# A change to a kernel

A Trainium2 kernel in raw Bass. Each change is traced through the code before it is run; then its result is given, and at the end why.

## The inputs

From the reference program:

~~~python
kernel_name = 'mk_gnn_resnorm_d2_gnn_r8_8c7efd'
~~~

The reference program's inputs, by name, type and shape:

~~~text
x: float32 [6250, 160]
src: int32 [200000]
dst: int32 [200000]
edge_attr_4: float32 [200000, 4]
edge_attr_8: float32 [200000, 8]
node_vec1: float32 [6250, 1]
L0_gnn_W_sc_s: float32 [64, 64]
L0_gnn_W_sc_v: float32 [32, 32]
L0_gnn_W1_s: float32 [64, 64]
L0_gnn_W1_v: float32 [32, 32]
L0_gnn_W2_s: float32 [96, 64]
L0_gnn_W2_v: float32 [96, 32]
L0_gnn_W3: float32 [96, 1]
L0_gnn_fcW1: float32 [8, 64]
L0_gnn_fcW2: float32 [64, 192]
L1_gnn_W1: float32 [64, 64]
L1_gnn_W2: float32 [32, 64]
L1_gnn_W3: float32 [64, 32]
L1_gnn_W4: float32 [32, 32]
L1_gnn_W5: float32 [32, 32]
L1_gnn_Ws: float32 [64, 64]
L1_gnn_Wv: float32 [32, 32]
~~~

## The kernel

This version passes the check below. Parts that the changes do not touch are left out, as marked.

~~~python
from contextlib import ExitStack
import numpy as np
import concourse.bass as bass
from concourse import mybir
ALU = mybir.AluOpType
ACT = mybir.ActivationFunctionType
F32 = mybir.dt.float32
I32 = mybir.dt.int32
AX = mybir.AxisListType
P = 128
NODES, EDGES = 6250, 200000
MUL0, MUL1 = 64, 32
D = MUL0 + 3 * MUL1
NY = 4
RAD, HID = 8, 64
WNUM = 2 * MUL0 + 2 * MUL1
CH = 7
CHUNK = CH * P
NCH = -(-EDGES // CHUNK)
RING = 4
assert NCH % RING == 0
TILES = NCH * CH
EPAD = TILES * P
WIN = P // NY
FRONT = (CH + 1) // 2
SPAN = FRONT * P
G = 7
NT = -(-NODES // P)
NG = NT // G
XT_RING = 3
assert NG * G == NT and NG % XT_RING == 1
LOOPS = NCH // RING
ROW = NY * D
BLOCKS = ROW // P
PIECE = 512
TOTAL_ROWS = (LOOPS - 1) * PIECE
BATCH = 5
EARLY, LATE = 2, (LOOPS - 1) // BATCH - 2
EARLY_NODES = EARLY * BATCH * PIECE // NY
assert TOTAL_ROWS >= (NODES + WIN) * NY
PROD = 2 * D
OUTS = (1 + D, D)
INV3, INV6 = 1 / np.sqrt(3.0), 1 / np.sqrt(6.0)
MIX = 1 / np.sqrt(MUL0 + MUL1)
C1 = np.sqrt(3.0 / (MUL0 + 2 * MUL1))
LIN_S, LIN_V = 1 / np.sqrt(MUL0), 1 / np.sqrt(MUL1)
NEIGHBORS = 10.0
EPS = 1e-5
TURN = 2 * np.pi
TURN_HI = 6.28125
TURN_MID = float(np.float32(TURN - TURN_HI))
TURN_LO = float(TURN - TURN_HI - TURN_MID)
ROUND = 1.5 * 2.0**23
PI_IN = 3.1415925
def load_and_embed(nc, io, keep):
    with ExitStack() as ctx:
        def sb(name, shape, dt=F32):
            return ctx.enter_context(nc.sbuf_tensor(name, shape, dt))
        def sem(name):
            return ctx.enter_context(nc.semaphore(name))
# ... lines 61 to 67 left out
        warm = sb("warm", [P, 1])
        range_rows = sb("range_rows", [NCH // 2, 2, 2], I32)
        least = sb("least", [P, 2, 2 * LOOPS])
        banks = ctx.enter_context(nc.psum_tensor("embed_banks", [P, G, 512], F32))
# ... lines 72 to 92 left out
        def _(sp):
            def load_columns(g):
                h, cols = g % XT_RING, slice(g * (G * P), (g + 1) * (G * P))
                sp.dma_start(xt_a[:, h, :], io["x_t"][0:P, cols]).then_inc(xt_in[h], 16)
                sp.dma_start(xt_b[:, h, :], io["x_t"][P:D, cols]).then_inc(xt_in[h], 16)
            def clear(k):
                rows = keep["total0"][k * (BATCH * PIECE):(k + 1) * (BATCH * PIECE), :]
                sp.dma_start(rows.rearrange("(k p r) f -> p k (r f)", p=P, r=PIECE // P),
                             keep["zeros"][:].unsqueeze(1).broadcast_to([P, BATCH, PIECE // P * D])
                             ).then_inc(keep["early_zeros"], 16)
            sp.dma_start(embed_a[:], io["embed_a"]).then_inc(embed_in, 16)
            sp.dma_start(embed_b[:], io["embed_b"]).then_inc(embed_in, 16)
            load_columns(0)
            sp.dma_start(keep["attr"][:], io["attr"]).then_inc(attr_in, 16)
            load_columns(1)
            load_columns(2)
            for name, place in weights:
                sp.dma_start(place[:], io[name]).then_inc(weights_in, 16)
            for g in range(XT_RING, NG):
                sp.wait_ge(embedded, (g - XT_RING + 1) * G)
                load_columns(g)
            sp.wait_ge(zeros_made, 1)
            clear(0)
            sp.wait_ge(rows_stored, 16 * NG)
            for k in range(1, EARLY):
                clear(k)
        @block.tensor
        def _(pe):
            pe.wait_ge(embed_scaled, 2)
            def embed_group(g, i, h):
                pe.wait_ge(xt_in[h], i * 32 + 32)
                for t in range(G):
                    pe.wait_ge(self_out, g * G + (t + 1))
                    out = banks[:, t, 0:2 * D].rearrange("p (a f) -> p a f", a=2)
                    cols = slice(t * P, t * P + P)
                    pe.matmul(out[:, :, 0:P], xt_a[:, h, cols], embed_a[:], start=True, stop=True)
                    pe.matmul(out[:, :, P:], xt_b[:, h, cols], embed_b[:], start=True, stop=True).then_inc(embedded, 1)
            with pe.Fori(0, NG // XT_RING) as i:
                for h in range(XT_RING):
                    embed_group(i * XT_RING + h, i, h)
            embed_group(NG - 1, NG // XT_RING, 0)
        @block.scalar
        def _(act):
            act.wait_ge(zeros_made, 1)
            nc.scalar.activation(warm[:], keep["zeros"][:, 0:1], ACT.Copy)
            act.wait_ge(attr_in, 16)
            with act.Fori(0, NG) as g:
                for t in range(G):
                    n = g * G + t
                    act.wait_ge(embedded, n + 1)
                    nc.scalar.activation(keep["rows"][:, bass.ds(n, 1), :].rearrange("p t f -> p (t f)"),
                                         banks[:, t, 0:D], ACT.Copy, scale=keep["attr"][:, bass.ds(n, 1)]
                                         ).then_inc(rows_out, 1)
                act.wait_ge(rows_out, g * G + G)
                act.dma_start(keep["src_table"].rearrange("(t p) f -> p t f", p=P)[:, bass.ds(g * G, G), :],
                              keep["rows"][:, bass.ds(g * G, G), :]).then_inc(rows_stored, 16)
            act.wait_ge(rows_stored, 16 * NG)
        @block.vector
        def _(dve):
            nc.vector.memset(keep["zeros"][:], 0.0).then_inc(zeros_made, 1)
            nc.vector.memset(least[:], float(NODES))
            dve.sem_inc(self_out, G)
            dve.wait_ge(embed_in, 32)
            nc.vector.tensor_scalar(embed_a[0:MUL0], embed_a[0:MUL0], float(LIN_S), None, ALU.mult)
            nc.vector.tensor_scalar(embed_a[MUL0:], embed_a[MUL0:], float(LIN_V), None,
                                    ALU.mult).then_inc(embed_scaled, 1)
            nc.vector.tensor_scalar(embed_b[:], embed_b[:], float(LIN_V), None, ALU.mult).then_inc(embed_scaled, 1)
            dve.wait_ge(chunks_in, 16)
            nc.vector.tensor_reduce(range_rows[:, :, 0], dst_chunks[:], AX.X, ALU.min)
            nc.vector.tensor_reduce(range_rows[:, :, 1], dst_chunks[:], AX.X, ALU.max).then_inc(ranges_made, 1)
            dve.wait_ge(attr_in, 16)
            def take_self(groups):
                with dve.Fori(*groups) as g:
                    for t in range(G):
                        n = g * G + t
                        dve.wait_ge(rows_out, n + 1)
                        nc.vector.tensor_scalar(keep["sc"][:, bass.ds(n, 1), :].rearrange("p t f -> p (t f)"),
                                                banks[:, t, D:2 * D], keep["attr"][:, bass.ds(n, 1)], None,
                                                ALU.mult).then_inc(self_out, 1)
            take_self((0, 3))
            dve.wait_ge(ranges_in, 16)
            nc.vector.tensor_copy(keep["first_node"][:], keep["ranges"][:].rearrange("p (c r) -> p c r", r=2)[:, :, 0])
            dve.drain()
            nc.vector.tensor_reduce(least[:, 0, 0:LOOPS], keep["first_node"][:].rearrange("p (l r) -> p l r", r=RING),
                                    AX.X, ALU.min)
            reach, at = 1, 0
            while reach < LOOPS:
                dve.drain()
                nc.vector.tensor_tensor(least[:, 1 - at, 0:LOOPS], least[:, at, 0:LOOPS],
                                        least[:, at, reach:reach + LOOPS], ALU.min)
                reach, at = 2 * reach, 1 - at
            for first, then in ((1 / P, -(P - 1) / (2 * P)), (1.0, ROUND), (1.0, -ROUND)):
                dve.drain()
                nc.vector.tensor_scalar(least[:, at, 0:LOOPS], least[:, at, 0:LOOPS], first, then, ALU.mult, ALU.add)
            dve.drain()
            nc.vector.tensor_copy(keep["ready"][:], least[:, at, 0:LOOPS])
            take_self((3, 5))
            dve.wait_ge(dst_in, 16)
            nc.vector.tensor_copy(keep["dst"][:], dst_int[:])
            dve.wait_ge(weights_in, 16 * len(weights))
            nc.vector.tensor_scalar(keep["fc2"][:], keep["fc2"][:], float(1 / np.sqrt(HID)), None, ALU.mult)
            nc.vector.tensor_tensor(keep["map0"][:], keep["map0"][:],
                                    map0_scale[:].broadcast_to([P, BLOCKS, OUTS[0]]), ALU.mult)
            dve.drain()
            nc.vector.tensor_scalar(keep["map0"][:, :, 0:1], keep["map0"][:, :, 0:1], 0.1, None, ALU.mult)
            take_self((5, NG))
        @block.gpsimd
        def _(pool):
            pool.dma_start(dst_chunks[:], io["dst_chunks"]).then_inc(chunks_in, 16)
            pool.dma_start(keep["src"][:], io["src"]).then_inc(src_in, 16)
            pool.dma_start(dst_int[:], io["dst"]).then_inc(dst_in, 16)
            pool.wait_ge(ranges_made, 1)
            pool.dma_start(keep["range_table"].rearrange("a (p q) -> (a p) q", q=4),
                           range_rows[:].rearrange("p a b -> p (a b)")).then_inc(ranges_stored, 16)
            pool.wait_ge(ranges_stored, 16)
            pool.dma_start(keep["ranges"][:], keep["range_table"].broadcast_to([P, 2 * NCH])).then_inc(ranges_in, 16)
            for part in range(2):
                if part == 0:
                    pool.wait_ge(embedded, 3 * G)
                else:
                    pool.wait_ge(rows_stored, 16 * NG)
                half = slice(part * (TILES // 2), (part + 1) * (TILES // 2))
                pool.dma_start(keep["y"][:, half, :], io["y"][:, half, :]).then_inc(keep["y_in"], 16)
            pool.wait_ge(src_in, 16)
            pool.wait_ge(dst_in, 16)
            pool.wait_ge(ranges_in, 16)
def sum_over_edges(nc, io, keep, layer, result=None):
    weighted = layer == 0
    table = keep["src_table"] if weighted else keep["x1_table"]
    total = keep["total0"] if weighted else keep["total1"]
    width = PROD if weighted else D
    with ExitStack() as ctx:
        def sb(name, shape, dt=F32):
            return ctx.enter_context(nc.sbuf_tensor(f"{name}{layer}", shape, dt))
        def sem(name):
            return ctx.enter_context(nc.semaphore(f"{name}{layer}"))
        def psum(name, shape):
            return ctx.enter_context(nc.psum_tensor(f"{name}{layer}", shape, F32))
# ... lines 231 to 239 left out
        moments = sb("moments", [P, 2])
        norm = sb("norm", [P, 4])
        window = psum("window", [P, 512])
        turn_bank = psum("turn_bank", [P, 512])
        map_bank = psum("map_bank", [P, 512])
        if weighted:
            product = sb("product", [P, 2, CH, PROD])
            radial = sb("radial", [2 * RAD, 2, SPAN])
# ... lines 248 to 259 left out
        chunk_begun = sem("chunk_begun")
        spread_ready = sem("spread_ready")
        window_ready = sem("window_ready")
        window_added = sem("window_added")
        slab_in = sem("slab_in")
        slab_stored = sem("slab_stored")
        all_stored = sem("all_stored")
        late_rows_seen = sem("late_rows_seen")
        totals_complete = sem("totals_complete")
        sums_in = sem("sums_in")
        transposed = sem("transposed")
        turned_out = sem("turned_out")
        mapped = sem("mapped")
        results_out = sem("results_out")
        relus_used = sem("relus_used")
        var_ready = sem("var_ready")
        std_ready = sem("std_ready")
        normed = sem("normed")
        result_stored = sem("result_stored")
        zeros_in_loop = sem("zeros_in_loop")
        next_zeros = sem("next_zeros")
        block = ctx.enter_context(nc.Block())
        node_map = keep["map0"] if weighted else keep["map1"]
        outs = OUTS[layer]
        results = map_bank[:, P:P + outs]
        banks_of = [[0, 1], [4, 5], [6], [2, 3]]
        NB = len(banks_of)
        def node_counter(eng, name):
            counter = eng.alloc_register(f"{name}{layer}")
            eng.reg_mov(counter, 0)
            return counter
        def tile_of(eng, counter):
            return eng.snap(counter, min_val=0, max_val=NT - 1)
        def if_ready(eng, i, counter, work):
            ready = eng.value_load(keep["ready"][0:1, bass.ds(i, 1)])
            tile = tile_of(eng, counter)
            with eng.If(ready > tile):
                work(tile)
                eng.reg_add(counter, counter, 1)
        def if_begun(eng, begun, counter, work):
            first, tile = eng.snap(begun), tile_of(eng, counter)
            with eng.If(first > tile):
                work(tile)
                eng.reg_add(counter, counter, 1)
        def over_rest(eng, counter, *works):
            with eng.Fori(tile_of(eng, counter), NT) as tile:
                for work in works:
                    work(tile)
        def over_chunks(eng, step):
            with eng.Fori(0, NCH // RING - 1) as i:
                for h in range(RING):
                    step(i * RING + h, i, h)
            for h in range(RING):
                step(NCH - RING + h, NCH // RING - 1, h)
        def is_last(c, ahead):
            return isinstance(c, int) and c + ahead >= NCH
        def lap(i, h, ring):
            return i * (RING // ring) + (h // ring + 1)
        def bounds(eng, c, addressed=False):
            known = dict(min_val=0, max_val=NODES - 1) if addressed else {}
            lo = eng.value_load(keep["ranges"][0:1, bass.ds(c * 2, 1)], **known)
            hi = eng.value_load(keep["ranges"][0:1, bass.ds(c * 2 + 1, 1)], **known)
            return lo, hi
        def stage_indices(copy, c, h):
            copy(indices[:, h, :], keep["src"][:, bass.ds(c * CH, CH)]).then_inc(indices_ready, 1)
        @block.gpsimd
        def _(pool):
            def gather(c, h):
                pool.wait_ge(indices_ready, c + 1)
                pool.sem_inc(gathers_begun, 1)
                for k in range(CH):
                    pool.indirect_dma_start(
                        gathered[:, h, k, :], None, table,
                        bass.IndirectOffsetOnAxis(indices[:, h, k:k + 1], axis=0),
                    ).then_inc(rows_in[h], 16)
            for c in range(RING):
                gather(c, c)
            def gather_ahead(c, i, h):
                if is_last(c, RING):
                    return
                if weighted:
                    pool.wait_ge(w_used, (c + 1) * NB)
                else:
                    pool.wait_ge(chunk_begun, c + 2)
                gather(c + RING, h)
            over_chunks(pool, gather_ahead)
        @block.sync
        def _(sp):
            passes = sp.alloc_register(f"sp_passes{layer}")
            sp.reg_mov(passes, 0)
            if weighted:
                sp.wait_ge(keep["early_zeros"], 16 * EARLY)
            sp.dma_start(slab[:], total[0:P, :]).then_inc(slab_stored, 16)
            begun = node_counter(sp, "sp_begun")
            def load_node(tile):
                n = sp.snap(passes)
                sp.wait_ge(slab_stored, n * 16 + 16)
                sp.sem_inc(totals_complete, 1)
                sp.wait_ge(transposed, tile + 1)
                sp.dma_start(sums[:], total[0:NT * P * NY, :].rearrange("(t p d) f -> t p (d f)", p=P, d=NY)[
                    bass.ds(tile, 1)].rearrange("t p f -> p (t f)")).then_inc(sums_in, 16)
            def add_windows(c, early=False):
                lo, hi = bounds(sp, c, addressed=True)
                if early:
                    with sp.If(hi >= EARLY_NODES - WIN):
                        sp.wait_ge(zeros_in_loop, 16 * BATCH * LATE)
                        sp.sem_inc(late_rows_seen, 1)
                with sp.Fori(lo, hi + 1, WIN) as base:
                    n = sp.snap(passes)
                    rows = total[bass.ds(base * NY, P), :]
                    sp.wait_ge(slab_stored, n * 16 + 16)
                    sp.dma_start(slab[:], rows).then_inc(slab_in, 16)
                    sp.wait_ge(window_added, n + 2)
                    sp.dma_start(rows, slab[:]).then_inc(slab_stored, 16)
                    sp.reg_add(passes, passes, 1)
            def loop_step(i, early=False):
                if_ready(sp, i, begun, load_node)
                for h in range(RING):
                    add_windows(i * RING + h, early)
            if weighted:
                with sp.Fori(0, LATE) as i:
                    loop_step(i, early=True)
                sp.wait_ge(zeros_in_loop, 16 * BATCH * LATE)
            with sp.Fori(LATE if weighted else 0, LOOPS) as i:
                loop_step(i)
            over_rest(sp, begun, load_node)
            n = sp.snap(passes)
            sp.wait_ge(slab_stored, n * 16 + 16)
            sp.sem_inc(all_stored, 1)
        @block.tensor
        def _(pe):
            def make_hidden(c, i, h):
                pe.wait_ge(radial_in[h % 2], lap(i, h, 2) * 32)
                if not (isinstance(c, int) and c == 0):
                    pe.wait_ge(hid_active, c)
                pe.matmul(hid_bank[:, 0:SPAN], keep["fc1"][:], radial[:, h % 2, :],
                          start=True, stop=True).then_inc(hid_ready, 1)
# ... lines 397 to 427 left out
            def turn_node(tile):
                pe.wait_ge(sums_in, tile * 16 + 16)
                pe.wait_ge(results_out, tile + 1)
                for k in range(BLOCKS):
                    out = turn_bank[:, k * P:(k + 1) * P] if k < BLOCKS - 1 else map_bank[:, 0:P]
                    mm = pe.transpose(out, sums[:, k * P:(k + 1) * P], keep["identity"][:])
                mm.then_inc(transposed, 1)
            def map_node(tile):
                pe.wait_ge(turned_out, tile + 1)
                for k in range(BLOCKS):
                    mm = pe.matmul(results, turned[:, k * P:(k + 1) * P], node_map[:, k, :],
                                   start=(k == 0), stop=(k == BLOCKS - 1))
                mm.then_inc(mapped, 1)
            begun, done = node_counter(pe, "pe_begun"), node_counter(pe, "pe_done")
            pe.sem_inc(transposed, 1)
            if weighted:
                make_hidden(0, 0, 0)
                make_weights(0)
                make_hidden(1, 0, 1)
            def step(c, i, h):
                if weighted and not is_last(c, 1):
                    make_weights(c + 1)
                if weighted and not is_last(c, 2):
                    make_hidden(c + 2, i, h + 2)
                sum_windows(c, i, h)
                if h == 1:
                    if_ready(pe, i, begun, turn_node)
                if h == 2:
                    if_begun(pe, begun, done, map_node)
# ... lines 457 to 459 left out
        def _(act):
            def turn_out(tile):
                act.wait_ge(transposed, tile + 2)
                nc.scalar.copy(turned[:, 0:512], turn_bank[:])
                nc.scalar.copy(turned[:, 512:], map_bank[:, 0:P]).then_inc(turned_out, 1)
            def take_results(tile):
                act.wait_ge(mapped, tile + 1)
                if weighted:
                    nc.scalar.copy(keep["rows"][:, bass.ds(tile, 1), :].rearrange("p t f -> p (t f)"), results[:, 1:])
                    nc.scalar.copy(keep["angle"][:, bass.ds(tile, 1)], results[:, 0:1]).then_inc(results_out, 1)
                else:
                    act.wait_ge(relus_used, tile + 1)
                    nc.scalar.activation(relus[:], results, ACT.Relu).then_inc(results_out, 1)
            begun, done = node_counter(act, "act_begun"), node_counter(act, "act_done")
            act.sem_inc(results_out, 1)
            if not weighted:
                closed = node_counter(act, "act_closed")
                def close_node(tile):
                    act.wait_ge(var_ready, tile + 1)
                    nc.scalar.activation(norm[:, 1:2], norm[:, 0:1], ACT.Sqrt).then_inc(std_ready, 1)
                    act.wait_ge(normed, tile + 1)
                    act.dma_start(result.rearrange("(t p) f -> p t f", p=P)[:, bass.ds(tile, 1), :],
                                  keep["rows"][:, bass.ds(tile, 1), :]).then_inc(result_stored, 16)
                for c in range(RING):
                    stage_indices(nc.scalar.copy, c, c)
                def stage_ahead(c, i, h):
                    if not is_last(c, RING):
                        act.wait_ge(rows_in[h], lap(i, h, RING) * (16 * CH))
                        stage_indices(nc.scalar.copy, c + RING, h)
                    if h == 1:
                        if_ready(act, i, begun, turn_out)
                    if h == 2:
                        if_begun(act, begun, done, take_results)
                    if h == 3:
                        if_begun(act, begun, closed, close_node)
                over_chunks(act, stage_ahead)
                over_rest(act, begun, turn_out, take_results, close_node)
                act.wait_ge(result_stored, 16 * NT)
                return
            def load_radial(c, h):
                for rows, at, n in ((slice(0, RAD), 0, SPAN), (slice(RAD, 2 * RAD), SPAN, CHUNK - SPAN)):
                    act.dma_start(radial[rows, h % 2, 0:n],
                                  io["radial_t"][:, bass.ds(c * CHUNK + at, n)]).then_inc(radial_in[h % 2], 16)
            act.wait_ge(pad_cleared, 1)
            load_radial(0, 0)
            load_radial(1, 1)
            def activate(c, i, h):
                if not (isinstance(c, int) and c == 0):
                    act.wait_ge(w_ready, c * NB)
                act.wait_ge(hid_ready, c + 1)
                nc.scalar.activation(hidden[:], hid_bank[:, 0:SPAN], ACT.Silu,
                                     scale=float(1 / np.sqrt(RAD))).then_inc(hid_active, 1)
                if not is_last(c, 2):
                    load_radial(c + 2, h)
            def clear(table, at):
                return act.dma_start(table[bass.ds(at, PIECE), :].rearrange("(p r) f -> p (r f)", p=P),
                                     keep["zeros"][:])
            def loop_step(i, late=False):
                for h in range(1, RING + 1):
                    activate(i * RING + h, i, h)
                    if h == 2:
                        clear(keep["total1"], i * PIECE).then_inc(next_zeros, 16)
                    if late:
                        for k in (0, 1) if h == 1 else (h,):
                            clear(total, (i * BATCH + (EARLY * BATCH + k)) * PIECE).then_inc(zeros_in_loop, 16)
                    if h == 3:
                        if_ready(act, i, begun, turn_out)
                    if h == 4:
                        if_begun(act, begun, done, take_results)
            activate(0, 0, 0)
            with act.Fori(0, LATE) as i:
                loop_step(i, late=True)
            with act.Fori(LATE, LOOPS - 1) as i:
                loop_step(i)
            for h in range(1, RING):
                activate(NCH - RING + h, LOOPS - 1, h)
            if_ready(act, LOOPS - 1, begun, turn_out)
            if_begun(act, begun, done, take_results)
            over_rest(act, begun, turn_out, take_results)
            act.wait_ge(next_zeros, 16 * (LOOPS - 1))
        @block.vector
        def _(dve):
            passes = dve.alloc_register(f"dve_passes{layer}")
            dve.reg_mov(passes, 0)
            def weigh(c, i, h):
                slot, half = h % RING, h % 2
                dve.wait_ge(rows_in[slot], lap(i, h, RING) * (16 * CH))
                if not is_last(c, RING):
                    stage_indices(nc.vector.tensor_copy, c + RING, slot)
                for b, tiles in enumerate(banks_of):
                    m, pair = len(tiles), slice(tiles[0], tiles[-1] + 1)
                    dve.wait_ge(w_ready, c * NB + b + 1)
                    w = w_banks[:, b, 0:m * WNUM].rearrange("p (t w) -> p t w", t=m)
                    nc.vector.tensor_tensor(
                        product[:, half, pair, :].rearrange("p t (a f) -> p t a f", a=2)[:, :, :, 0:MUL0],
                        w[:, :, 0:2 * MUL0].rearrange("p t (a f) -> p t a f", a=2),
                        gathered[:, slot, pair, 0:MUL0].unsqueeze(2).broadcast_to([P, m, 2, MUL0]), ALU.mult)
                    for j, k in enumerate(tiles):
                        last = nc.vector.tensor_tensor(
                            product[:, half, k, :].rearrange("p (a f) -> p a f", a=2)[:, :, MUL0:D].rearrange(
                                "p a (c u) -> p a c u", c=3),
                            w[:, j, 2 * MUL0:].rearrange("p (a u) -> p a u", a=2).unsqueeze(2).broadcast_to(
                                [P, 2, 3, MUL1]),
                            gathered[:, slot, k, MUL0:D].rearrange("p (c u) -> p c u", c=3).unsqueeze(1).broadcast_to(
                                [P, 2, 3, MUL1]), ALU.mult)
                    last.then_inc(w_used, 1)
            def make_spread(c):
                dve.drain()
                for k in range(CH):
                    ins = nc.vector.scalar_tensor_tensor(
                        spread[:, k, :].rearrange("p (n d) -> p n d", d=NY),
                        keep["node_of_column"][:].rearrange("p (n d) -> p n d", d=NY),
                        offset[:, k:k + 1],
                        keep["y"][:, bass.ds(c * CH + k, 1), :].broadcast_to([P, WIN, NY]),
                        ALU.is_equal, ALU.mult)
                    if k in (1, CH - 1):
                        ins.then_inc(spread_ready, 1)
            def add_window(n):
                dve.wait_ge(slab_in, n * 16 + 16)
                dve.wait_ge(window_ready, n + 1)
                if not weighted:
                    nc.vector.tensor_tensor(slab[:], window[:, 0:D], slab[:], ALU.add).then_inc(window_added, 1)
                else:
                    nc.vector.scalar_tensor_tensor(slab[:], window[:, 0:D], keep["harmonic_mask"][:, 0:1],
                                                   slab[:], ALU.mult, ALU.add)
                    dve.drain()
                    nc.vector.scalar_tensor_tensor(slab[:], window[:, D:PROD], keep["harmonic_mask"][:, 1:2],
                                                   slab[:], ALU.mult, ALU.add).then_inc(window_added, 1)
                dve.reg_add(passes, passes, 1)
            def sum_windows(c, between):
                nc.vector.tensor_scalar(offset[:], keep["dst"][:, bass.ds(c * CH, CH)],
                                        keep["first_node"][:, bass.ds(c, 1)], None,
                                        ALU.subtract).then_inc(chunk_begun, 1)
                n = dve.snap(passes)
# ... lines 594 to 596 left out
                add_window(n)
                with dve.If(hi - lo >= WIN):
                    with dve.Fori(lo + WIN, hi + 1, WIN):
                        n = dve.snap(passes)
                        nc.vector.tensor_scalar(offset[:], offset[:], float(-WIN), None, ALU.add)
                        make_spread(c)
                        add_window(n)
            if weighted:
                dve.wait_ge(keep["y_in"], 32)
            dve.sem_inc(window_added, 1)
            if weighted:
                nc.vector.memset(radial[:, :, CHUNK - SPAN:], 0.0)
                dve.drain().then_inc(pad_cleared, 1)
                for c in range(RING):
                    stage_indices(nc.vector.tensor_copy, c, c)
                weigh(0, 0, 0)
            def normalise_node(tile):
                row = keep["rows"][:, bass.ds(tile, 1), :].rearrange("p t f -> p (t f)")
                dve.wait_ge(results_out, tile + 2)
                nc.vector.scalar_tensor_tensor(row, row, 2.0, relus[:], ALU.mult, ALU.add).then_inc(relus_used, 1)
                dve.drain()
                nc.vector.bn_stats(stats6[:], row)
                dve.drain()
                nc.vector.bn_aggr(moments[:], stats6[:])
                dve.drain()
                nc.vector.tensor_scalar(norm[:, 0:1], moments[:, 1:2], EPS, None, ALU.add).then_inc(var_ready, 1)
                dve.wait_ge(std_ready, tile + 1)
                nc.vector.reciprocal(norm[:, 2:3], norm[:, 1:2])
                dve.drain()
                nc.vector.scalar_tensor_tensor(norm[:, 3:4], moments[:, 0:1], -1.0, norm[:, 2:3], ALU.mult, ALU.mult)
                dve.drain()
                nc.vector.tensor_scalar(row, row, norm[:, 2:3], norm[:, 3:4], ALU.mult, ALU.add).then_inc(normed, 1)
            def step(c, i, h):
                if weighted and not is_last(c, 1):
                    sum_windows(c, lambda: weigh(c + 1, i, h + 1))
                else:
                    sum_windows(c, lambda: None)
                if not weighted and h == 3:
                    if_ready(dve, i, begun, normalise_node)
            if not weighted:
                begun = node_counter(dve, "dve_begun")
                dve.sem_inc(relus_used, 1)
            over_chunks(dve, step)
            if not weighted:
                over_rest(dve, begun, normalise_node)
def close_layer_0(nc, io, keep):
    with ExitStack() as ctx:
        def sb(name, shape, dt=F32):
            return ctx.enter_context(nc.sbuf_tensor(name, shape, dt))
        def sem(name):
            return ctx.enter_context(nc.semaphore(name))
        x = sb("x_rows", [P, NT, D])
        ang = sb("ang", [P, NT])
        turns = sb("turns", [P, NT])
        below = sb("below", [P, NT])
        angles = sb("angles", [P, 2, NT])
        sines = sb("sines", [P, 2, NT])
        sine_attr = sb("sine_attr", [P, NT])
        stats6 = sb("row_stats6", [P, G, 6])
        stats2 = sb("row_stats2", [P, G, 2])
        stats = sb("row_stats", [P, NT, 2])
        norm = sb("row_norm", [P, 4, NT])
        mid_s = sb("mid_s", [MUL0, ROW])
        mid_v = sb("mid_v", [MUL1, 3, ROW])
        end_s = sb("end_s", [MUL0, MUL0])
        end_v = sb("end_v", [MUL1, MUL1])
        map1_scale = sb("map1_scale", [P, BLOCKS, 4])
        mix_banks = ctx.enter_context(nc.psum_tensor("mix_banks", [P, 2, 512], F32))
        x_in = sem("x_in")
        mids_in = sem("mids_in")
        mixed = sem("mixed")
        angles_ready = sem("angles_ready")
        sines_ready = sem("sines_ready")
        scaled_ready = sem("sine_attr_ready")
        weighted = sem("rows_weighted")
        var_ready = sem("row_var_ready")
        std_ready = sem("row_std_ready")
        shift_ready = sem("shift_ready")
        normed = sem("rows_normed")
        x1_stored = sem("x1_stored")
        block = ctx.enter_context(nc.Block())
        def row(place, n):
            return place[:, bass.ds(n, 1), :].rearrange("p t f -> p (t f)")
        def rows_of(place, g):
            return place[:, bass.ds(g * G, G), :].rearrange("p t f -> p (t f)")
        @block.sync
        def _(sp):
            for at, n in ((0, G), (G, 2 * G), (3 * G, 4 * G)):
                sp.dma_start(x[:, at:at + n, :], io["x"][:, at:at + n, :]).then_inc(x_in, 16)
            for place, name in ((mid_s, "mid_s"), (mid_v, "mid_v"), (end_s, "end_s"), (end_v, "end_v"),
                                (map1_scale, "map1_scale")):
                sp.dma_start(place[:], io[name]).then_inc(mids_in, 16)
            with sp.Fori(0, NG) as g:
                sp.wait_ge(normed, g + 1)
                sp.dma_start(keep["x1_table"].rearrange("(t p) f -> p t f", p=P)[:, bass.ds(g * G, G), :],
                             keep["rows"][:, bass.ds(g * G, G), :]).then_inc(x1_stored, 16)
            sp.wait_ge(x1_stored, 16 * NG)
        @block.tensor
        def _(pe):
            pe.wait_ge(mids_in, 16 * 5)
            for k in range(BLOCKS):
                cols = slice(k * P, (k + 1) * P)
                pe.matmul(mix_banks[:, 0, k * MUL0:(k + 1) * MUL0], mid_s[:, cols], end_s[:], start=True, stop=True)
                for c in range(3):
                    at = (k * 3 + c) * MUL1
                    mm = pe.matmul(mix_banks[:, 1, at:at + MUL1], mid_v[:, c, cols], end_v[:], start=True, stop=True)
            mm.then_inc(mixed, 1)
        @block.scalar
        def _(act):
            act.wait_ge(angles_ready, 1)
            nc.scalar.activation(sines[:], angles[:], ACT.Sin).then_inc(sines_ready, 1)
            nc.scalar.activation(norm[:, 1, 0:1], keep["zeros"][:, 0:1], ACT.Sqrt)
            act.wait_ge(scaled_ready, 1)
            def weigh(g):
                for place, factor in ((keep["rows"], sine_attr[:, :]), (keep["sc"], sines[:, 1, :])):
                    for t in range(G):
                        n = g * G + t
                        ins = nc.scalar.activation(row(place, n), row(place, n), ACT.Copy,
                                                   scale=factor[:, bass.ds(n, 1)])
                    ins.then_inc(weighted, 1)
            def root(g):
                act.wait_ge(var_ready, g + 1)
                at = bass.ds(g * G, G)
                nc.scalar.activation(norm[:, 1, at], norm[:, 0, at], ACT.Sqrt).then_inc(std_ready, 1)
            def normalise(g):
                act.wait_ge(shift_ready, g + 1)
                for t in range(G):
                    n = g * G + t
                    ins = nc.scalar.activation(row(keep["rows"], n), row(keep["rows"], n), ACT.Identity,
                                               bias=norm[:, 3, bass.ds(n, 1)], scale=norm[:, 2, bass.ds(n, 1)])
                ins.then_inc(normed, 1)
            weigh(0)
            with act.Fori(0, NG - 1) as g:
                weigh(g + 1)
                root(g)
                normalise(g)
            root(NG - 1)
            normalise(NG - 1)
        @block.vector
        def _(dve):
            vv = nc.vector
            vv.tensor_tensor(ang[:], keep["angle"][:], keep["attr"][:], ALU.mult)
            dve.drain()
            vv.tensor_scalar(turns[:], ang[:], float(1 / TURN), ROUND, ALU.mult, ALU.add)
            dve.drain()
            vv.tensor_scalar(turns[:], turns[:], -ROUND, None, ALU.add)
            for part in (TURN_HI, TURN_MID, TURN_LO):
                dve.drain()
                vv.scalar_tensor_tensor(ang[:], turns[:], -part, ang[:], ALU.mult, ALU.add)
            dve.drain()
            vv.tensor_scalar(below[:], ang[:], float(np.pi / 2), float(-TURN), ALU.is_gt, ALU.mult)
            vv.tensor_scalar(angles[:, 1, :], ang[:], float(np.pi / 2), None, ALU.add)
            vv.tensor_scalar(angles[:, 0, :], ang[:], PI_IN, -PI_IN, ALU.min, ALU.max)
            dve.drain()
            vv.tensor_tensor(angles[:, 1, :], angles[:, 1, :], below[:], ALU.add)
            dve.drain()
            vv.tensor_scalar(angles[:, 1, :], angles[:, 1, :], PI_IN, -PI_IN, ALU.min,
                             ALU.max).then_inc(angles_ready, 1)
            dve.wait_ge(sines_ready, 1)
            vv.tensor_tensor(sine_attr[:], sines[:, 0, :], keep["attr"][:], ALU.mult).then_inc(scaled_ready, 1)
            dve.wait_ge(x_in, 16 * 3)
            def add(g):
                dve.wait_ge(weighted, g * 2 + 1)
                vv.tensor_tensor(rows_of(keep["rows"], g), rows_of(keep["rows"], g), rows_of(x, g), ALU.add)
                dve.drain()
                dve.wait_ge(weighted, g * 2 + 2)
                vv.tensor_tensor(rows_of(keep["rows"], g), rows_of(keep["rows"], g), rows_of(keep["sc"], g), ALU.add)
            def take_stats(g):
                dve.drain()
                for t in range(G):
                    vv.bn_stats(stats6[:, t, :], row(keep["rows"], g * G + t))
                dve.drain()
                for t in range(G):
                    vv.bn_aggr(stats2[:, t, :], stats6[:, t, :])
                dve.drain()
                at = bass.ds(g * G, G)
                vv.tensor_copy(stats[:, at, :], stats2[:])
                vv.tensor_scalar(norm[:, 0, at], stats2[:, :, 1], EPS, None, ALU.add).then_inc(var_ready, 1)
            def make_shift(g):
                at = bass.ds(g * G, G)
                dve.wait_ge(std_ready, g + 1)
                vv.reciprocal(norm[:, 2, at], norm[:, 1, at])
                dve.drain()
                vv.scalar_tensor_tensor(norm[:, 3, at], stats[:, at, 0], -1.0, norm[:, 2, at],
                                        ALU.mult, ALU.mult).then_inc(shift_ready, 1)
            add(0)
            take_stats(0)
            with dve.Fori(0, NG - 1) as g:
                add(g + 1)
                make_shift(g)
                take_stats(g + 1)
            dve.wait_ge(mixed, 1)
            vv.tensor_tensor(keep["map1"][:, :, 0:MUL0],
                             mix_banks[:, 0, 0:BLOCKS * MUL0].rearrange("p (k f) -> p k f", k=BLOCKS),
                             map1_scale[:, :, 0:1].broadcast_to([P, BLOCKS, MUL0]), ALU.mult)
            vv.tensor_tensor(keep["map1"][:, :, MUL0:].rearrange("p k (c u) -> p k c u", c=3),
                             mix_banks[:, 1, 0:BLOCKS * 3 * MUL1].rearrange("p (k c u) -> p k c u", k=BLOCKS, c=3),
                             map1_scale[:, :, 1:].unsqueeze(3).broadcast_to([P, BLOCKS, 3, MUL1]), ALU.mult)
            make_shift(NG - 1)
def build(nc, io, out):
    with ExitStack() as ctx:
        def sb(name, shape, dt=F32):
            return ctx.enter_context(nc.sbuf_tensor(name, shape, dt))
        keep = {
            "rows": sb("rows", [P, NT, D]),
            "sc": sb("self_rows", [P, NT, D]),
            "angle": sb("angle", [P, NT]),
            "attr": sb("node_attr", [P, NT]),
            "src": sb("edge_src", [P, TILES + CH], I32),
            "dst": sb("edge_dst", [P, TILES]),
            "y": sb("edge_y", [P, TILES, NY]),
            "ranges": sb("ranges", [P, 2 * NCH], I32),
            "first_node": sb("first_node", [P, NCH]),
            "ready": sb("ready", [P, LOOPS], I32),
            "fc1": sb("fc1", [2 * RAD, 2 * HID]),
            "fc2": sb("fc2", [2 * HID, WNUM]),
            "map0": sb("map0", [P, BLOCKS, OUTS[0]]),
            "map1": sb("map1", [P, BLOCKS, OUTS[1]]),
            "node_of_column": sb("node_of_column", [P, P]),
            "identity": sb("identity", [P, P]),
            "harmonic_mask": sb("harmonic_mask", [P, 2]),
            "zeros": sb("zeros", [P, PIECE // P * D]),
            "y_in": ctx.enter_context(nc.semaphore("y_in")),
            "early_zeros": ctx.enter_context(nc.semaphore("early_zeros")),
            "src_table": nc.dram_tensor("src_table", (NT * P, D), F32, kind="Internal").ap(),
            "x1_table": nc.dram_tensor("x1_table", (NT * P, D), F32, kind="Internal").ap(),
            "total0": nc.dram_tensor("total0", (TOTAL_ROWS, D), F32, kind="Internal").ap(),
            "total1": nc.dram_tensor("total1", (TOTAL_ROWS, D), F32, kind="Internal").ap(),
            "range_table": nc.dram_tensor("range_table", (1, 2 * NCH), I32, kind="Internal").ap(),
        }
        load_and_embed(nc, io, keep)
        sum_over_edges(nc, io, keep, 0)
        close_layer_0(nc, io, keep)
        sum_over_edges(nc, io, keep, 1, out)
def kernel(**inputs):
    import numpy as np
    import concourse.bacc as bacc
    from concourse.bass_utils import run_bass_kernel_spmd
    f = {name: np.asarray(a) for name, a in inputs.items()}
    def by_node(a):
        full = np.zeros((NT * P, a.shape[1]), a.dtype)
        full[:NODES] = a
        return np.ascontiguousarray(full.reshape(NT, P, -1).transpose(1, 0, 2))
    def by_edge(a, fill=0):
        full = np.full((EPAD, a.shape[1]), fill, a.dtype)
        full[:EDGES] = a
        return full
    def in_tiles(a):
        return np.ascontiguousarray(a.reshape(TILES, P, -1).transpose(1, 0, 2))
    def by_component(a):
        v = a[:, MUL0:].reshape(len(a), MUL1, 3).transpose(0, 2, 1)
        return np.concatenate([a[:, :MUL0], v.reshape(len(a), 3 * MUL1)], axis=1)
    def scalars(d):
        return slice(d * D, d * D + MUL0)
    def vectors(d, c):
        at = d * D + MUL0 + c * MUL1
        return slice(at, at + MUL1)
    def in_blocks(a):
        return np.ascontiguousarray(a.reshape(BLOCKS, P, -1).transpose(1, 0, 2))
    x, y = by_component(f["x"]), f["edge_attr_4"]
    x_t = np.zeros((D, NT * P), x.dtype)
    x_t[:, :NODES] = x.T
    embed = np.zeros((D, 2, D), x.dtype)
    for a, kind in enumerate(("W1", "W_sc")):
        embed[:MUL0, a, :MUL0] = f[f"L0_gnn_{kind}_s"]
        for c in range(3):
            embed[vectors(0, c), a, vectors(0, c)] = f[f"L0_gnn_{kind}_v"]
    map0 = np.zeros((ROW, OUTS[0]), x.dtype)
    map0_scale = np.full((ROW, 1), MIX / np.sqrt(NEIGHBORS), np.float32)
    mid_s = np.zeros((MUL0, ROW), x.dtype)
    mid_v = np.zeros((MUL1, 3, ROW), x.dtype)
    map1_scale = np.full((ROW, 4), C1 * LIN_V * INV3, np.float32)
    map1_scale[:, 0] = MIX * LIN_S
    map0[scalars(0), 0:1], map0[scalars(0), 1:1 + MUL0] = f["L0_gnn_W3"][:MUL0], f["L0_gnn_W2_s"][:MUL0]
    mid_s[:, scalars(0)] = f["L1_gnn_W1"].T
    for c in range(3):
# ... lines 873 to 883 left out
        for d, comp, sign in ((b, a, 1.0), (a, b, -1.0)):
            mid_v[:, c, vectors(1 + d, comp)] = f["L1_gnn_W5"].T
            map1_scale[vectors(1 + d, comp), 1 + c] = sign * C1 * LIN_V * INV6
    fc1 = np.zeros((2 * RAD, 2 * HID), x.dtype)
    fc1[:RAD, :HID] = fc1[RAD:, HID:] = f["L0_gnn_fcW1"]
    dst = by_edge(f["dst"].astype(np.int32)[:, None], f["dst"][-1])
# ... lines 890 to 914 left out
    io = {name: nc.dram_tensor(f"in_{name}", a.shape, mybir.dt.from_np(a.dtype), kind="ExternalInput").ap()
          for name, a in arrays.items()}
    out = nc.dram_tensor("out_rows", (NT * P, D), F32, kind="ExternalOutput").ap()
    build(nc, io, out)
    run = run_bass_kernel_spmd(nc, [{f"in_{name}": a for name, a in arrays.items()}], core_ids=[0])
    rows = run.results[0]["out_rows"][:NODES]
# ... lines 921 to 923 left out
~~~

## The check

Each version is built for the chip and then run in the instruction-level simulator with its race detector on. The run must end, and the outputs must be finite and agree with the reference within bounds. A version can fail by a data race, a semaphore race, a deadlock, NaN or inf, wrong values, a read of memory that it has not written, or a refusal by the build. The simulator fills memory that was never written with NaN and refuses most reads of bytes that still belong to an earlier tile.

## Change 1, to the kernel above

~~~diff
--- before.py
+++ after.py
@@ -278,6 +278,7 @@
         result_stored = sem("result_stored")
         zeros_in_loop = sem("zeros_in_loop")
         next_zeros = sem("next_zeros")
+        x_in = sem("x_in")
         block = ctx.enter_context(nc.Block())
         node_map = keep["map0"] if weighted else keep["map1"]
         outs = OUTS[layer]
@@ -514,7 +515,10 @@
             def clear(table, at):
                 return act.dma_start(table[bass.ds(at, PIECE), :].rearrange("(p r) f -> p (r f)", p=P),
                                      keep["zeros"][:])
-            def loop_step(i, late=False):
+            def loop_step(i, late=False, group=None):
+                if group is not None:
+                    act.dma_start(keep["x"][:, bass.ds(group * G, G), :],
+                                  io["x"][:, bass.ds(group * G, G), :]).then_inc(x_in, 16)
                 for h in range(1, RING + 1):
                     activate(i * RING + h, i, h)
                     if h == 2:
@@ -529,7 +533,9 @@
             activate(0, 0, 0)
             with act.Fori(0, LATE) as i:
                 loop_step(i, late=True)
-            with act.Fori(LATE, LOOPS - 1) as i:
+            with act.Fori(LATE, LATE + NG) as i:
+                loop_step(i, group=i - LATE)
+            with act.Fori(LATE + NG, LOOPS - 1) as i:
                 loop_step(i)
             for h in range(1, RING):
                 activate(NCH - RING + h, LOOPS - 1, h)
@@ -537,6 +543,7 @@
             if_begun(act, begun, done, take_results)
             over_rest(act, begun, turn_out, take_results)
             act.wait_ge(next_zeros, 16 * (LOOPS - 1))
+            act.wait_ge(x_in, 16 * NG)
         @block.vector
         def _(dve):
             passes = dve.alloc_register(f"dve_passes{layer}")
@@ -645,7 +652,7 @@
             return ctx.enter_context(nc.sbuf_tensor(name, shape, dt))
         def sem(name):
             return ctx.enter_context(nc.semaphore(name))
-        x = sb("x_rows", [P, NT, D])
+        x = keep["x"]
         ang = sb("ang", [P, NT])
         turns = sb("turns", [P, NT])
         below = sb("below", [P, NT])
@@ -661,14 +668,12 @@
         end_s = sb("end_s", [MUL0, MUL0])
         end_v = sb("end_v", [MUL1, MUL1])
         map1_scale = sb("map1_scale", [P, BLOCKS, 4])
+        warm = sb("warm_root", [P, 1])
         mix_banks = ctx.enter_context(nc.psum_tensor("mix_banks", [P, 2, 512], F32))
-        x_in = sem("x_in")
         mids_in = sem("mids_in")
         mixed = sem("mixed")
         angles_ready = sem("angles_ready")
         sines_ready = sem("sines_ready")
-        scaled_ready = sem("sine_attr_ready")
-        weighted = sem("rows_weighted")
         var_ready = sem("row_var_ready")
         std_ready = sem("row_std_ready")
         shift_ready = sem("shift_ready")
@@ -681,8 +686,6 @@
             return place[:, bass.ds(g * G, G), :].rearrange("p t f -> p (t f)")
         @block.sync
         def _(sp):
-            for at, n in ((0, G), (G, 2 * G), (3 * G, 4 * G)):
-                sp.dma_start(x[:, at:at + n, :], io["x"][:, at:at + n, :]).then_inc(x_in, 16)
             for place, name in ((mid_s, "mid_s"), (mid_v, "mid_v"), (end_s, "end_s"), (end_v, "end_v"),
                                 (map1_scale, "map1_scale")):
                 sp.dma_start(place[:], io[name]).then_inc(mids_in, 16)
@@ -705,15 +708,7 @@
         def _(act):
             act.wait_ge(angles_ready, 1)
             nc.scalar.activation(sines[:], angles[:], ACT.Sin).then_inc(sines_ready, 1)
-            nc.scalar.activation(norm[:, 1, 0:1], keep["zeros"][:, 0:1], ACT.Sqrt)
-            act.wait_ge(scaled_ready, 1)
-            def weigh(g):
-                for place, factor in ((keep["rows"], sine_attr[:, :]), (keep["sc"], sines[:, 1, :])):
-                    for t in range(G):
-                        n = g * G + t
-                        ins = nc.scalar.activation(row(place, n), row(place, n), ACT.Copy,
-                                                   scale=factor[:, bass.ds(n, 1)])
-                    ins.then_inc(weighted, 1)
+            nc.scalar.activation(warm[:], keep["zeros"][:, 0:1], ACT.Sqrt)
             def root(g):
                 act.wait_ge(var_ready, g + 1)
                 at = bass.ds(g * G, G)
@@ -725,13 +720,9 @@
                     ins = nc.scalar.activation(row(keep["rows"], n), row(keep["rows"], n), ACT.Identity,
                                                bias=norm[:, 3, bass.ds(n, 1)], scale=norm[:, 2, bass.ds(n, 1)])
                 ins.then_inc(normed, 1)
-            weigh(0)
-            with act.Fori(0, NG - 1) as g:
-                weigh(g + 1)
+            with act.Fori(0, NG) as g:
                 root(g)
                 normalise(g)
-            root(NG - 1)
-            normalise(NG - 1)
         @block.vector
         def _(dve):
             vv = nc.vector
@@ -753,16 +744,16 @@
             vv.tensor_scalar(angles[:, 1, :], angles[:, 1, :], PI_IN, -PI_IN, ALU.min,
                              ALU.max).then_inc(angles_ready, 1)
             dve.wait_ge(sines_ready, 1)
-            vv.tensor_tensor(sine_attr[:], sines[:, 0, :], keep["attr"][:], ALU.mult).then_inc(scaled_ready, 1)
-            dve.wait_ge(x_in, 16 * 3)
+            vv.tensor_tensor(sine_attr[:], sines[:, 0, :], keep["attr"][:], ALU.mult)
+            dve.drain()
             def add(g):
-                dve.wait_ge(weighted, g * 2 + 1)
-                vv.tensor_tensor(rows_of(keep["rows"], g), rows_of(keep["rows"], g), rows_of(x, g), ALU.add)
-                dve.drain()
-                dve.wait_ge(weighted, g * 2 + 2)
-                vv.tensor_tensor(rows_of(keep["rows"], g), rows_of(keep["rows"], g), rows_of(keep["sc"], g), ALU.add)
+                for part, factor, rest in ((keep["rows"], sine_attr[:, :], x), (keep["sc"], sines[:, 1, :], keep["rows"])):
+                    for t in range(G):
+                        n = g * G + t
+                        vv.scalar_tensor_tensor(row(keep["rows"], n), row(part, n), factor[:, bass.ds(n, 1)],
+                                                row(rest, n), ALU.mult, ALU.add)
+                    dve.drain()
             def take_stats(g):
-                dve.drain()
                 for t in range(G):
                     vv.bn_stats(stats6[:, t, :], row(keep["rows"], g * G + t))
                 dve.drain()
@@ -800,6 +791,7 @@
         keep = {
             "rows": sb("rows", [P, NT, D]),
             "sc": sb("self_rows", [P, NT, D]),
+            "x": sb("x_rows", [P, NT, D]),
             "angle": sb("angle", [P, NT]),
             "attr": sb("node_attr", [P, NT]),
             "src": sb("edge_src", [P, TILES + CH], I32),
~~~

### Trace

1. The diff, in order.
 - `sum_over_edges`: new semaphore `x_in{layer}`.
 - Scalar `loop_step`: new `group` argument, with a DMA `io["x"]` → `keep["x"]` that adds 16 to `x_in`.
 - Scalar loops: `(LATE, LOOPS-1)` is split at `LATE + NG`; a final wait `x_in >= 16*NG` is added.
 - `close_layer_0`: `x` is now `keep["x"]`; `warm_root` [P,1] is new; semaphores `x_in`, `scaled_ready`, `weighted` go; the sync loads of x go.
 - Scalar engine there: the warm Sqrt writes `warm`; `weigh` goes; a plain loop of `root`, `normalise`.
 - Vector engine there: `sine_attr` gets a drain instead of a semaphore; `add` is now 14 `scalar_tensor_tensor` and two drains; the first drain of `take_stats` goes.
 - `build`: `x_rows` [P,NT,D] enters `keep`.

2. Constants. CHUNK = 896, NCH = 224, TILES = 1568, LOOPS = 56, NT = 49, NG = 7, D = 160, BLOCKS = 5, LATE = 55//5 − 2 = 9. The scalar loops cover i = 0..8, 9..15 and 16..54. Together that is 0..54, as before, so `activate`, the clears of `total1` and the counters keep their trips; `next_zeros` still reaches 16·55 = 880.

3. Does the longer life of x overflow SBUF? It costs 49·160·4 = 31360 bytes per partition. `keep`: three row buffers 94080, angle and attr 392, src 6300, dst 6272, y 25088, ranges 1792, first_node 896, ready 224, fc1 512, fc2 768, map0 3220, map1 3200, node_of_column and identity 1024, mask 8, zeros 2560; total 146336. The Trainium skill's SBUF page gives about 208 KiB usable, so about 66500 bytes remain for each phase. Layer 0 shows product 17920 and radial 4096. Some allocations are left out; from their uses, gathered needs 4·7·160·4 = 17920, spread 3584, hidden 2048, sums and turned 2560 each, slab and relus 640 each, which makes about 52000. Roughly 14 KB stays free. The embedding phase uses two 10752-byte xt buffers, dst_chunks 7168, dst_int 6272 and small ones, under 40000. The closing phase only loses a buffer. No space fault appears.

4. Are the new DMA's indices right? At i = 9, group = 0 and the slice is 0..6. At i = 12, group = 3 and the slice is 21..27. At i = 15, group = 6 and the slice is 42..48, the last of 49. Source and destination are both [128, 7, 160] F32, the dtype and layout that the removed loads used. The queue is the scalar engine's, with a plain copy and no cast. Layer 1 returns before `loop_step`, so only layer 0 loads.

5. Could `x_in` be met too early? Seven DMAs may be in flight on one semaphore, and a partial count would prove nothing: the Trainium skill's DMA page says that only the full count means that the data landed. The only wait is `act.wait_ge(x_in, 16 * NG)`, 112, exactly the sum of all increments. It cannot pass with a DMA unfinished, and it cannot hang because all seven trips are unconditional. The wait stands at the end of the scalar block of layer 0, before the closing block opens, the same position that `next_zeros` uses for `total1`. Nothing else names `keep["x"]` earlier, so no reader or writer meets these loads.

6. Who writes what the new `add` reads? `rows` comes from layer 0's `take_results`, `sc` from the embedding phase, `x` from step 5. `sines` comes from the Sin activation, which increments `sines_ready`; the vector engine waits for 1 and covers both halves. `sine_attr` is written by the vector engine and then used as a pointer scalar on that same engine. That is the hazard in which the Trainium skill's vector page reports stale scalars; the added `dve.drain()` stands between them. The scalar engine no longer reads `sine_attr`, so its semaphore has no remaining user.

7. Does the two-part `add` hold? For g = 0, part one writes row n = 0..6 as rows·sine_attr + x, each row in place and separate. A drain follows. Part two reads `sc`, `sines[:, 1, :]` and the updated row, giving sc·cosine + row. A drain follows again. The sum is the old one: rows·sine_attr + x + sc·sines[1]. All operands are SBUF F32 starting at partition 0, with factor [P,1] as scalar, legal for this engine. In the old version `sc` was overwritten; now it is not, and this function reads the unscaled `sc` exactly once per row. Values agree.

8. Does dropping the first drain in `take_stats` expose a read? In the loop the order is `add(g + 1)`, `make_shift(g)`, `take_stats(g + 1)`. `add` ends with a drain after its last row write, so `bn_stats` reads finished rows. `make_shift` writes only `norm` planes 2 and 3, which `bn_stats` does not touch. `stats2` and `stats6` are reused after several drains. `stats` from `take_stats(0)` is read by `make_shift(0)` after both drains of `add(1)`. That closes as well.

9. Can the two engines deadlock? Vector: `add(0)`, `take_stats(0)` sets var_ready = 1, `add(1)`, then waits std_ready 1. Scalar `root(0)` needs var_ready 1 and gives std_ready 1, then waits shift_ready 1, which `make_shift(0)` gives. Middle, g = 3: `root(3)` needs var_ready 4, from `take_stats(3)` in the vector trip 2, which precedes the wait for std_ready 4. Last: `take_stats(6)` gives 7, `root(6)` gives std_ready 7, the final `make_shift(6)` gives shift_ready 7, `normalise(6)` gives normed 7 for the sync store. The `mixed` wait depends only on the tensor engine and `mids_in` at 80, which still has its five loads.

10. Do both engines touch one group of rows? `normalise(g)` follows shift_ready g+1, after the vector engine has finished `take_stats(g)`; meanwhile it works on g+1 or g+2. For `norm`, the scalar engine writes plane 1 of group g after var_ready and reads planes 2 and 3 after shift_ready; the vector engine by then writes other columns. The warm Sqrt now writes `warm_root`, which nobody reads, and its input `zeros` is old. Disjoint throughout.

11. Weighing. No step left a fault. The riskiest new access is the vector read of `keep["x"]`, loaded a whole phase earlier; it is closed by `act.wait_ge(x_in, 16 * NG)`. The remaining doubt is the left-out allocations in the space total. The forecast is a pass.

Verdict before the run: it passes the check (chance of passing: 90 in 100).

### Result

The version passed the check.

## Why change 1 passed

A near version failed with a data race:

~~~text
RaceCondition: Single-core race (core 0)
WRITE(row_norm) without proper synchronization with prior op WRITE(row_norm) which is Activation instruction #1034, but this WRITE is only synchronized with Activation instructions through #1033.
Prior Instruction I-3858 : ACT Activation out=[dt.float32@row_norm_set+49:[[196, 128], [1, 1]]] in=[dt.float32@zeros_set:[[640, 128], [1, 1]], 0, 1, 0] func=ActivationFunctionType.Sqrt 
Current Instruction I-3879 : ACT Activation out=[dt.float32@row_norm_set:R[Activation_tmp_3877][[196, 128], [1, 7]]] in=[dt.float32@row_norm_set:R[Activation_tmp_3871][[196, 128], [1, 7]], 0, 1, 0] func=ActivationFunctionType.Sqrt  update:S[row_std_ready]++1
~~~

From that version to this one:

~~~diff
--- before.py
+++ after.py
@@ -669,4 +669,5 @@
         end_v = sb("end_v", [MUL1, MUL1])
         map1_scale = sb("map1_scale", [P, BLOCKS, 4])
+        warm = sb("warm_root", [P, 1])
         mix_banks = ctx.enter_context(nc.psum_tensor("mix_banks", [P, 2, 512], F32))
         mids_in = sem("mids_in")
@@ -708,5 +709,5 @@
             act.wait_ge(angles_ready, 1)
             nc.scalar.activation(sines[:], angles[:], ACT.Sin).then_inc(sines_ready, 1)
-            nc.scalar.activation(norm[:, 1, 0:1], keep["zeros"][:, 0:1], ACT.Sqrt)
+            nc.scalar.activation(warm[:], keep["zeros"][:, 0:1], ACT.Sqrt)
             def root(g):
                 act.wait_ge(var_ready, g + 1)
~~~

The easiest place to break is the warm-up Sqrt on the scalar engine. It has no `.then_inc`, and the change removes what used to follow it: the `scaled_ready` wait and `weigh`. In the passing kernel `ins.then_inc(weighted, 1)` came after that Sqrt. The vector engine waited on `weighted` before `take_stats` raised `var_ready`, and `root` waited on `var_ready`, so the chain covered the Sqrt.

After the change the last scalar increment before `root(0)` is `sines_ready`, on the Sin, which precedes the Sqrt. In `root(0)`, `act.wait_ge(var_ready, g + 1)` therefore proves that the Sin finished, and proves nothing of the Sqrt.

In the near version the Sqrt wrote `norm[:, 1, 0:1]`. The message shows I-3858 writing `row_norm_set+49`, plane 1, column 0, and I-3879, which updates `row_std_ready`, writing seven elements of `row_norm`: likely `root(0)`, whose columns 0 to 6 include that one. "Only synchronized with Activation instructions through #1033" fits the Sin as the last covered instruction.

Here `nc.scalar.activation(warm[:], keep["zeros"][:, 0:1], ACT.Sqrt)` writes `warm_root`, which nothing else touches. The rule comes from the message: for this checker, two writes by the scalar engine to the same bytes need a completion wait or an explicit drain between them, and program order does not serve.

On a chip. No chip run of this version is shown, and a pass in the simulator leaves that open.

The trace in hindsight. The forecast was right. Step 10 decided it: "The warm Sqrt now writes `warm_root`, which nobody reads". It did not note that the removed `weighted` chain had ordered the old write before `root(0)`, and step 11 named the load of `keep["x"]` as riskiest.

Step 3 is false in "The closing phase only loses a buffer": it also gains `warm_root`, 4 bytes per partition by shape. The totals recount: 146336 for `keep`, about 66500 left, 51968 for the layer 0 buffers listed, about 14500 free.

Step 3 took the shapes of `gathered`, `spread`, `hidden`, `sums`, `turned`, `slab` and `relus` from their uses, since those lines are left out. The pass settles that the build found space, and that the checker saw no race in the `x_in` loads or the drains.

To carry over. When a change removes a block of scalar-engine work with its semaphores, check each earlier instruction there that has no increment of its own, such as a table warm-up: if its output overlaps a later write, the removed increment may have been its only ordering.
